# A change to a kernel

A Trainium2 kernel in Tile for eight cores. Each change is traced through the code before it is run; then its result is given, and at the end why.

## The inputs

From the reference program:

~~~python
kernel_name = 'mk_conv_seq_d1_conv_nchw256_124839'
_drawn_inputs = setup_float32
def setup_float32(seed: int = 0):
    np.random.seed(seed)
    _w = jnp.asarray
    def _rec_inputs():
        import jax
        import jax.numpy as jnp
        _gk = jax.random.key(0)
        x = 7.22e-05 + 1 * jax.random.normal(jax.random.fold_in(_gk, 1), (32, 256, 32, 32), jnp.float32)
        return x
    x = _rec_inputs()
    def _L0_conv_setup():
        import jax, jax.numpy as jnp
        import numpy as np
        EPS = 1e-05
        GROUPS = 8
        def group_norm(x, w, b):
            B, C, H, W = x.shape
            xg = x.reshape(B, GROUPS, C // GROUPS, H, W)
            mu = xg.mean(axis=(2, 3, 4), keepdims=True)
            var = xg.var(axis=(2, 3, 4), keepdims=True)
            xn = ((xg - mu) * jax.lax.rsqrt(var + EPS)).reshape(B, C, H, W)
            return xn * w[None, :, None, None] + b[None, :, None, None]
        key = jax.random.key(0)
        ks = jax.random.split(key, 6)
        B, C, H, W = (32, 256, 32, 32)
        x = jax.random.normal(ks[0], (B, C, H, W), dtype=jnp.float32)
        norm_w = jnp.ones((C,), dtype=jnp.float32)
        norm_b = jnp.zeros((C,), dtype=jnp.float32)
        qkv_w = jax.random.normal(ks[1], (3 * C, C), dtype=jnp.float32) * C ** (-0.5)
        proj_w = jax.random.normal(ks[2], (C, C), dtype=jnp.float32) * C ** (-0.5)
        proj_b = jnp.zeros((C,), dtype=jnp.float32)
        return {'x': x, 'norm_w': norm_w, 'norm_b': norm_b, 'qkv_w': qkv_w, 'proj_w': proj_w, 'proj_b': proj_b}
    _L0_conv_all = _L0_conv_setup()
    _L0_conv_in = {k: v for k, v in _L0_conv_all.items() if k in ('norm_w', 'norm_b', 'qkv_w', 'proj_w', 'proj_b', )}
    del _L0_conv_all
    return {
        "x": x,
        "L0_conv_norm_w": _L0_conv_in["norm_w"],
        "L0_conv_norm_b": _L0_conv_in["norm_b"],
        "L0_conv_qkv_w": _L0_conv_in["qkv_w"],
        "L0_conv_proj_w": _L0_conv_in["proj_w"],
        "L0_conv_proj_b": _L0_conv_in["proj_b"],
    }
def setup_float32(seed=0):
    import zlib
    import numpy as np
    out = dict(_drawn_inputs(seed))
    spreads = {'L0_conv_norm_w': (1.0, 0.2), 'L0_conv_norm_b': (0.0, 0.1), 'L0_conv_proj_b': (0.0, 0.1)}
    factors = {}
    for name, (base, spread) in spreads.items():
        noise = np.random.default_rng([zlib.crc32(name.encode()), seed]).standard_normal(out[name].shape)
        drawn = base * np.exp(spread * noise) if base else spread * noise
        out[name] = jnp.asarray(drawn.astype(out[name].dtype))
    for name, factor in factors.items():
        out[name] = (out[name] * factor).astype(out[name].dtype)
    return out
def setup_inputs():
    return {k: jnp.asarray(v).astype(jnp.bfloat16) for k, v in setup_float32(0).items()}
~~~

## The kernel

This version passes the check below.

~~~python
import concourse.bass as bass
import concourse.tile as tile
from concourse import mybir
from concourse.kernels.custom_comms.operand import get_peer_info
from concourse.libnrt import ArmIdentity
BF16 = mybir.dt.bfloat16
F32 = mybir.dt.float32
ALU = mybir.AluOpType
ACT = mybir.ActivationFunctionType
ENG = mybir.EngineType
AX = mybir.AxisListType
NCORES = 8
C = 256
N = 1024
NIMG = 4
NH = 2
HN = N // NH
CT = 2
MT = N // 128
NS = MT // 2
EPS = 1e-5
Z_HI = 2.0 ** 60
Z_LO = 2.0 ** -60
def input_shard_spec():
    return {"x": (("core_a", "core_b", "hbm"), None, None, None)}
def _phys_of_logical():
    return {ArmIdentity(k, n=128).logical: ArmIdentity(k, n=128).pa for k in range(128)}
def kernel(tc, ins, outs):
    nc = tc.nc
    x, out = ins["x"], outs[0]
    xv = x.rearrange("b (t p) h w -> b p t (h w)", p=128)
    ov = out.rearrange("b (t p) h w -> b p t (h w)", p=128)
    orv = out.rearrange("(r i) (t p) h w -> i t p r (h w)", p=128, i=NIMG)
    phys = _phys_of_logical()
    blocks = [(i, h) for i in range(NIMG) for h in range(NH)]
    NB = len(blocks)
    chunks = [(b, 0, CT) for b in range(NB - 1)] + [(NB - 1, c2, 1) for c2 in range(CT)]
    with (
        tc.sbuf_pool(name="const", bufs=1) as const,
        tc.sbuf_pool(name="xs", bufs=NIMG) as xs,
        tc.sbuf_pool(name="work", bufs=2) as work,
        tc.sbuf_pool(name="small", bufs=2) as small,
        tc.psum_pool(name="ps_s", bufs=2) as ps_s,
        tc.psum_pool(name="ps_o", bufs=2) as ps_o,
        tc.psum_pool(name="ps_g", bufs=2) as ps_g,
    ):
        recv = const.tile([128, NCORES - 1, NIMG, NH, CT, HN], BF16, name="recv")
        with (
            tc.collective(
                replica_groups=[list(range(NCORES))], shared_outs=[recv[:]], sems=len(chunks)
            ) as cc,
            tc.manual_schedule(engines={ENG.PE, ENG.DVE, ENG.Activation, ENG.SP}),
        ):
            xt = [xs.tile([128, NH, CT, HN], BF16, name="xt") for _ in range(NIMG)]
            wqkv = const.tile([128, 6, C], BF16, name="wqkv")
            wqkv_v = ins["L0_conv_qkv_w"].rearrange("(t p) c -> p t c", p=128)
            wp = const.tile([128, CT, C], BF16, name="wp")
            vecs = const.tile([128, 3, CT], BF16, name="vecs")
            def load_x(eng, i, h):
                eng.dma_start(out=xt[i][:, h], in_=xv[i][:, :, h * HN:(h + 1) * HN])
            load_x(nc.sync, 0, 0)
            load_x(nc.scalar, 0, 1)
            nc.sync.dma_start(out=wqkv[:, 0:4, :], in_=wqkv_v[:, 0:4, :])
            nc.scalar.dma_start(out=wqkv[:, 4:6, :], in_=wqkv_v[:, 4:6, :])
            nc.sync.dma_start(
                out=wp[:], in_=ins["L0_conv_proj_w"].rearrange("(t p) c -> p t c", p=128))
            for k, nm in enumerate(("L0_conv_norm_w", "L0_conv_norm_b", "L0_conv_proj_b")):
                nc.gpsimd.dma_start(
                    out=vecs[:, k, :], in_=ins[nm].rearrange("(t p) -> p t", p=128))
            nc.scalar.preload_act_table_set("natural_log_exp_and_others")
            for i in range(1, NIMG):
                for h in range(NH):
                    load_x(nc.sync, i, h)
            ones = const.tile([128, 512], BF16, name="ones")
            nc.vector.memset(ones[:], 1.0)
            ident = const.tile([128, 128], BF16, name="ident")
            nc.gpsimd.memset(ident[:], 0.0)
            nc.gpsimd.affine_select(
                out=ident[:], in_=ident[:], compare_op=ALU.not_equal, fill=1.0, base=0,
                pattern=[[-1, 128]], channel_multiplier=1)
            gmat = const.tile([128, 128], F32, name="gmat")
            nc.vector.memset(gmat[:], 0.0)
            for g in range(4):
                nc.vector.memset(gmat[32 * g:32 * g + 32, 32 * g:32 * g + 32], 1.0 / 32.0)
            mhalf = const.tile([128, CT], F32, name="mhalf")
            nc.vector.memset(mhalf[:], -0.5)
            vecf = const.tile([128, 3, CT], F32, name="vecf")
            def warm(k):
                ps = ps_s.tile([128, 2, HN], F32, name="s")
                for _ in range(k):
                    nc.tensor.matmul(ps[:, 0, :], ones[:, :128], ones[:], start=True, stop=True)
            hs, gs, vs, norms = {}, {}, {}, {}
            def norm_stats(i, h):
                if h == 0:
                    norms[i] = {"st": small.tile([128, CT, NH, 6], F32, name="st")}
                for ct in range(CT):
                    nc.vector.bn_stats(norms[i]["st"][:, ct, h, :], xt[i][:, h, ct, :])
            def norm_group(i):
                st = norms[i]["st"]
                mv = small.tile([128, CT, 2], F32, name="mv")
                for ct in range(CT):
                    nc.vector.bn_aggr(mv[:, ct, :], st[:, ct].rearrange("p h s -> p (h s)"))
                sq = small.tile([128, CT], F32, name="sq")
                nc.vector.tensor_tensor(sq[:], mv[:, :, 0], mv[:, :, 0], ALU.mult)
                nc.vector.tensor_tensor(mv[:, :, 1], mv[:, :, 1], sq[:], ALU.add)
                ps = ps_g.tile([128, 512], F32, name="ps")
                nc.tensor.matmul(ps[:, :2 * CT], gmat[:], mv[:].rearrange("p t s -> p (t s)"),
                                 start=True, stop=True)
                gm = small.tile([128, CT, 2], F32, name="gm")
                nc.vector.tensor_copy(gm[:].rearrange("p t s -> p (t s)"), ps[:, :2 * CT])
                var = small.tile([128, CT], F32, name="var")
                nc.vector.tensor_tensor(var[:], gm[:, :, 0], gm[:, :, 0], ALU.mult)
                nc.vector.tensor_tensor(var[:], gm[:, :, 1], var[:], ALU.subtract)
                nc.vector.tensor_scalar(var[:], var[:], 0.0, EPS, ALU.max, ALU.add)
                rstd = small.tile([128, CT], F32, name="rstd")
                nc.gpsimd.tensor_tensor(rstd[:], var[:], mhalf[:], ALU.pow)
                norms[i].update(gm=gm, rstd=rstd)
            def norm_apply(i):
                gm, rstd = norms[i]["gm"], norms[i]["rstd"]
                ab = small.tile([128, 2, CT], F32, name="ab")
                nc.vector.tensor_tensor(ab[:, 0], rstd[:], vecf[:, 0], ALU.mult)
                nc.vector.tensor_tensor(ab[:, 1], gm[:, :, 0], ab[:, 0], ALU.mult)
                nc.vector.tensor_tensor(ab[:, 1], vecf[:, 1], ab[:, 1], ALU.subtract)
                h_sb = work.tile([128, CT, N], BF16, name="h_sb")
                for ct in range(CT):
                    nc.vector.tensor_scalar(
                        h_sb[:, ct, :].rearrange("p (h n) -> p h n", h=NH), xt[i][:, :, ct, :],
                        ab[:, 0, ct:ct + 1], ab[:, 1, ct:ct + 1], ALU.mult, ALU.add)
                hs[i] = h_sb
            def gproj(i, k, evac):
                if k == 0:
                    gs[i] = work.tile([128, CT, N], BF16, name="g_sb")
                h, c2 = divmod(k, CT)
                ps = ps_g.tile([128, 512], F32, name="ps")
                for ct in range(CT):
                    nc.tensor.matmul(ps[:], msb[:, ct, c2 * 128:(c2 + 1) * 128],
                                     hs[i][:, ct, h * HN:(h + 1) * HN],
                                     start=ct == 0, stop=ct == 1)
                evac(gs[i][:, c2, h * HN:(h + 1) * HN], ps[:])
            def vproj(i, k, evac):
                if k == 0:
                    vs[i] = work.tile([128, MT, C], BF16, name="v_sb")
                ps = ps_g.tile([128, 512], F32, name="ps")
                for q in range(2):
                    mt = 2 * k + q
                    for ct in range(CT):
                        nc.tensor.matmul(ps[:, q * C:(q + 1) * C],
                                         hs[i][:, ct, mt * 128:(mt + 1) * 128],
                                         wvp[:, ct, :], start=ct == 0, stop=ct == 1)
                evac(vs[i][:, 2 * k:2 * k + 2, :].rearrange("p m c -> p (m c)"), ps[:])
            pts, pss, rzs, pos = {}, {}, {}, {}
            def scores(b, j):
                i, h = blocks[b]
                if j == 0:
                    pts[b] = work.tile([128, MT, HN], BF16, name="pt")
                pt = pts[b]
                ps = ps_s.tile([128, 2, HN], F32, name="s")
                for k in range(2):
                    mt = 2 * j + k
                    for ct in range(CT):
                        nc.tensor.matmul(ps[:, k, :], hs[i][:, ct, mt * 128:(mt + 1) * 128],
                                         gs[i][:, ct, h * HN:(h + 1) * HN],
                                         start=ct == 0, stop=ct == 1)
                nc.scalar.activation(pt[:, 2 * j:2 * j + 2, :], ps[:], ACT.Exp, scale=C ** -0.5)
            def keysum(b, j):
                pt = pts[b]
                if j == 1:
                    pss[b] = work.tile([128, 2, HN], BF16, name="sm")
                    nc.vector.tensor_tensor(pss[b][:], pt[:, 0:2], pt[:, 2:4], ALU.add)
                elif j > 1:
                    nc.vector.tensor_tensor(pss[b][:], pss[b][:], pt[:, 2 * j:2 * j + 2], ALU.add)
                if j == NS - 1:
                    s1 = work.tile([128, HN], BF16, name="s1")
                    nc.vector.tensor_tensor(s1[:], pss[b][:, 0], pss[b][:, 1], ALU.add)
                    pss[b] = s1
            zr = const.tile([128, 2, NB], F32, name="zr")
            def zsum(b):
                pz = ps_g.tile([128, 512], F32, name="ps")
                nc.tensor.matmul(pz[:], ones[:, :128], pss[b][:], start=True, stop=True)
                lz = work.tile([128, HN], F32, name="lz")
                nc.scalar.activation(lz[:], pz[:], ACT.Ln)
                rz = work.tile([128, HN], F32, name="rz")
                nc.scalar.activation(rz[:], lz[:], ACT.Exp, scale=-1.0)
                rzs[b] = rz
                nc.vector.tensor_reduce(zr[:, 0, b:b + 1], pz[:], AX.X, ALU.max)
                nc.vector.tensor_reduce(zr[:, 1, b:b + 1], pz[:], AX.X, ALU.min)
            def pv(b, c2, m0, m1):
                i, h = blocks[b]
                if m0 == 0:
                    pos[b, c2] = ps_o.tile([128, HN], F32, name="po")
                for mt in range(m0, m1):
                    nc.tensor.matmul(pos[b, c2][:], vs[i][:, mt, c2 * 128:(c2 + 1) * 128],
                                     pts[b][:, mt, :], start=mt == 0, stop=mt == MT - 1)
            def finish(b, c2):
                i, h = blocks[b]
                t = work.tile([128, HN], F32, name="t")
                nc.vector.tensor_tensor(t[:], pos[b, c2][:], rzs[b][:], ALU.mult)
                nc.vector.scalar_tensor_tensor(
                    xt[i][:, h, c2, :], t[:], vecf[:, 2, c2:c2 + 1], xt[i][:, h, c2, :],
                    ALU.add, ALU.add)
            def send(k):
                b, c0, cn = chunks[k]
                i, h = blocks[b]
                cs = slice(c0, c0 + cn)
                for arm in tc.SwitchCoreId([ENG.Pool, ENG.SP], n=128):
                    rank = arm.logical % NCORES
                    dst = phys[arm.logical - rank]
                    if rank != 0:
                        p = get_peer_info(arm.pa, dst)
                        cc.remote_dma(
                            recv[:, rank - 1, i, h, cs], xt[i][:, h, cs], remote_sem=cc.sems[k],
                            pid=p.peer_pid, routing_id=p.peer_routing_id,
                            dma_engine_mask=p.peer_dma_mask)
                    else:
                        inc = sum(
                            bin(get_peer_info(phys[arm.logical + r], dst).peer_dma_mask).count("1")
                            for r in range(1, NCORES))
                        if k == 0:
                            cc.wait_entry_barrier(synchronizes=[])
                        cc.wait_inc(cc.sems[k], inc, acquire=[recv[:, :, i, h, cs]])
                        ohs = slice(h * HN, (h + 1) * HN)
                        nc.sync.dma_start(out=ov[i][:, cs, ohs], in_=xt[i][:, h, cs])
                        for c2 in range(c0, c0 + cn):
                            nc.sync.dma_start(out=orv[i, c2][:, 1:, ohs], in_=recv[:, :, i, h, c2])
            act_evac = nc.scalar.copy
            dve_evac = nc.vector.tensor_copy
            warm(6)
            norm_stats(0, 0)
            norm_stats(0, 1)
            norm_group(0)
            nc.vector.tensor_copy(vecf[:], vecs[:])
            msb = const.tile([128, CT, C], BF16, name="msb")
            ps = ps_g.tile([128, 512], F32, name="ps")
            for ct in range(CT):
                for ot in range(CT):
                    nc.tensor.matmul(ps[:, ct * C:(ct + 1) * C],
                                     wqkv[:, ot, ct * 128:(ct + 1) * 128],
                                     wqkv[:, 2 + ot, :], start=ot == 0, stop=ot == 1)
            nc.scalar.copy(msb[:].rearrange("p t c -> p (t c)"), ps[:])
            wpt = const.tile([128, CT, C], BF16, name="wpt")
            pt_ = ps_g.tile([128, 1024], BF16, name="ps")
            for ot in range(CT):
                for c2 in range(CT):
                    nc.tensor.transpose(pt_[:, (2 * ot + c2) * 128:(2 * ot + c2 + 1) * 128],
                                        wp[:, c2, ot * 128:(ot + 1) * 128], ident[:])
            nc.scalar.copy(wpt[:].rearrange("p t c -> p (t c)"), pt_[:, :512])
            wvp = const.tile([128, CT, C], BF16, name="wvp")
            ps = ps_g.tile([128, 512], F32, name="ps")
            for ct in range(CT):
                for ot in range(CT):
                    nc.tensor.matmul(ps[:, ct * C:(ct + 1) * C],
                                     wqkv[:, 4 + ot, ct * 128:(ct + 1) * 128],
                                     wpt[:, ot, :], start=ot == 0, stop=ot == 1)
            nc.scalar.copy(wvp[:].rearrange("p t c -> p (t c)"), ps[:])
            norm_apply(0)
            warm(4)
            for k in range(4):
                gproj(0, k, act_evac if k % 2 else dve_evac)
            for b in range(NB + 1):
                i, h = blocks[b] if b < NB else (NIMG, 0)
                nxt = i + 1
                if b == NB:
                    pv(b - 1, 0, 0, MT)
                    zsum(b - 1)
                    pv(b - 1, 1, 0, MT)
                    finish(b - 1, 0)
                    send(NB - 1)
                    finish(b - 1, 1)
                    send(NB)
                    break
                for j in range(NS):
                    scores(b, j)
                    if h == 0:
                        vproj(i, j, act_evac)
                    elif nxt < NIMG:
                        gproj(nxt, j, act_evac)
                    if b > 0:
                        c2, q = divmod(j, 2)
                        if j == 1:
                            zsum(b - 1)
                        pv(b - 1, c2, q * NS, (q + 1) * NS)
                        if j == 2:
                            finish(b - 1, 0)
                    keysum(b, j)
                    if h == 0 and nxt < NIMG:
                        if j < NH:
                            norm_stats(nxt, j)
                        elif j == 2:
                            norm_group(nxt)
                        else:
                            norm_apply(nxt)
                if b > 0:
                    finish(b - 1, 1)
                    send(b - 1)
~~~

## The check

Each version is built for the chip and then run in the instruction-level simulator with its race detector on. The run must end, and the outputs must be finite and agree with the reference within bounds. A version can fail by a data race, a semaphore race, a deadlock, NaN or inf, wrong values, a read of memory that it has not written, or a refusal by the build. The simulator fills memory that was never written with NaN and refuses most reads of bytes that still belong to an earlier tile. Tile gives a tile its slot at its first write; tiles of one tag take their slots in the order in which the code first writes them, while other ready work may be reordered; a deadlock over slots is found when the kernel is built. The race detector takes semaphore waits and drains, with what follows from them, as order. Queue order serves between TensorE's matmuls and transposes, except in the row-tile case below; on another engine it does not order a compute instruction's write after an earlier compute instruction's read, whatever the distance. It also counts as data races, when nothing orders them, two engines on one PSUM bank and 32-partition quadrant, reads included; two matmuls from different row tiles of one tiling mode into one bank and quadrant; and two Pool instructions in which different Q7 cores both read or both write the same 16 partitions, the cores being counted from each operand's start partition. A wait on an engine's compute instruction covers its earlier compute instructions. Most reads of SBUF or PSUM bytes last written under another tensor's name are refused, padding included.

## Change 1, to the kernel above

~~~diff
--- before.py
+++ after.py
@@ -32,9 +32,12 @@
     ov = out.rearrange("b (t p) h w -> b p t (h w)", p=128)
     orv = out.rearrange("(r i) (t p) h w -> i t p r (h w)", p=128, i=NIMG)
     phys = _phys_of_logical()
-    blocks = [(i, h) for i in range(NIMG) for h in range(NH)]
+    blocks = [(i, h, 0, HN) for i in range(NIMG) for h in range(NH)][:-1]
+    blocks += [(NIMG - 1, NH - 1, 0, HN // 2), (NIMG - 1, NH - 1, HN // 2, HN // 2)]
     NB = len(blocks)
-    chunks = [(b, 0, CT) for b in range(NB - 1)] + [(NB - 1, c2, 1) for c2 in range(CT)]
+    chunks = [(b, 0, CT) for b in range(NB - 3)]
+    chunks += [(b, c2, 1) for b in range(NB - 3, NB) for c2 in range(CT)]
+    chunk_of = {(b, c0 + cn - 1): k for k, (b, c0, cn) in enumerate(chunks)}
     with (
         tc.sbuf_pool(name="const", bufs=1) as const,
         tc.sbuf_pool(name="xs", bufs=NIMG) as xs,
@@ -49,7 +52,7 @@
             tc.collective(
                 replica_groups=[list(range(NCORES))], shared_outs=[recv[:]], sems=len(chunks)
             ) as cc,
-            tc.manual_schedule(engines={ENG.PE, ENG.DVE, ENG.Activation, ENG.SP}),
+            tc.manual_schedule(engines={ENG.PE, ENG.DVE, ENG.Activation, ENG.SP, ENG.Pool}),
         ):
             xt = [xs.tile([128, NH, CT, HN], BF16, name="xt") for _ in range(NIMG)]
             wqkv = const.tile([128, 6, C], BF16, name="wqkv")
@@ -95,38 +98,46 @@
                     norms[i] = {"st": small.tile([128, CT, NH, 6], F32, name="st")}
                 for ct in range(CT):
                     nc.vector.bn_stats(norms[i]["st"][:, ct, h, :], xt[i][:, h, ct, :])
-            def norm_group(i):
+            def norm_pre(i, eng):
                 st = norms[i]["st"]
                 mv = small.tile([128, CT, 2], F32, name="mv")
                 for ct in range(CT):
                     nc.vector.bn_aggr(mv[:, ct, :], st[:, ct].rearrange("p h s -> p (h s)"))
                 sq = small.tile([128, CT], F32, name="sq")
-                nc.vector.tensor_tensor(sq[:], mv[:, :, 0], mv[:, :, 0], ALU.mult)
-                nc.vector.tensor_tensor(mv[:, :, 1], mv[:, :, 1], sq[:], ALU.add)
-                ps = ps_g.tile([128, 512], F32, name="ps")
-                nc.tensor.matmul(ps[:, :2 * CT], gmat[:], mv[:].rearrange("p t s -> p (t s)"),
+                eng.tensor_tensor(sq[:], mv[:, :, 0], mv[:, :, 0], ALU.mult)
+                eng.tensor_tensor(mv[:, :, 1], mv[:, :, 1], sq[:], ALU.add)
+                norms[i]["mv"] = mv
+            def norm_mm(i):
+                ps = ps_g.tile([128, CT, 2], F32, name="ps")
+                nc.tensor.matmul(ps[:].rearrange("p t s -> p (t s)"), gmat[:],
+                                 norms[i]["mv"][:].rearrange("p t s -> p (t s)"),
                                  start=True, stop=True)
+                norms[i]["ps"] = ps
+            def norm_post(i, eng):
                 gm = small.tile([128, CT, 2], F32, name="gm")
-                nc.vector.tensor_copy(gm[:].rearrange("p t s -> p (t s)"), ps[:, :2 * CT])
+                (nc.vector.tensor_copy if i == 0 else nc.scalar.copy)(gm[:], norms[i]["ps"][:])
                 var = small.tile([128, CT], F32, name="var")
-                nc.vector.tensor_tensor(var[:], gm[:, :, 0], gm[:, :, 0], ALU.mult)
-                nc.vector.tensor_tensor(var[:], gm[:, :, 1], var[:], ALU.subtract)
-                nc.vector.tensor_scalar(var[:], var[:], 0.0, EPS, ALU.max, ALU.add)
+                eng.tensor_tensor(var[:], gm[:, :, 0], gm[:, :, 0], ALU.mult)
+                eng.tensor_tensor(var[:], gm[:, :, 1], var[:], ALU.subtract)
+                eng.tensor_scalar(var[:], var[:], 0.0, EPS, ALU.max, ALU.add)
                 rstd = small.tile([128, CT], F32, name="rstd")
                 nc.gpsimd.tensor_tensor(rstd[:], var[:], mhalf[:], ALU.pow)
-                norms[i].update(gm=gm, rstd=rstd)
-            def norm_apply(i):
-                gm, rstd = norms[i]["gm"], norms[i]["rstd"]
                 ab = small.tile([128, 2, CT], F32, name="ab")
-                nc.vector.tensor_tensor(ab[:, 0], rstd[:], vecf[:, 0], ALU.mult)
-                nc.vector.tensor_tensor(ab[:, 1], gm[:, :, 0], ab[:, 0], ALU.mult)
-                nc.vector.tensor_tensor(ab[:, 1], vecf[:, 1], ab[:, 1], ALU.subtract)
-                h_sb = work.tile([128, CT, N], BF16, name="h_sb")
-                for ct in range(CT):
-                    nc.vector.tensor_scalar(
-                        h_sb[:, ct, :].rearrange("p (h n) -> p h n", h=NH), xt[i][:, :, ct, :],
-                        ab[:, 0, ct:ct + 1], ab[:, 1, ct:ct + 1], ALU.mult, ALU.add)
-                hs[i] = h_sb
+                eng.tensor_tensor(ab[:, 0], rstd[:], vecf[:, 0], ALU.mult)
+                eng.tensor_tensor(ab[:, 1], gm[:, :, 0], ab[:, 0], ALU.mult)
+                eng.tensor_tensor(ab[:, 1], vecf[:, 1], ab[:, 1], ALU.subtract)
+                norms[i]["ab"] = ab
+                hs[i] = work.tile([128, CT, N], BF16, name="h_sb")
+            def norm_apply(i, ct, halves, on_act=False):
+                ab = norms[i]["ab"]
+                h0, h1 = halves
+                o = hs[i][:, ct, h0 * HN:h1 * HN].rearrange("p (h n) -> p h n", h=h1 - h0)
+                if on_act:
+                    nc.scalar.activation(o, xt[i][:, h0:h1, ct, :], ACT.Identity,
+                                         scale=ab[:, 0, ct:ct + 1], bias=ab[:, 1, ct:ct + 1])
+                else:
+                    nc.vector.tensor_scalar(o, xt[i][:, h0:h1, ct, :], ab[:, 0, ct:ct + 1],
+                                            ab[:, 1, ct:ct + 1], ALU.mult, ALU.add)
             def gproj(i, k, evac):
                 if k == 0:
                     gs[i] = work.tile([128, CT, N], BF16, name="g_sb")
@@ -149,58 +160,72 @@
                                          wvp[:, ct, :], start=ct == 0, stop=ct == 1)
                 evac(vs[i][:, 2 * k:2 * k + 2, :].rearrange("p m c -> p (m c)"), ps[:])
             pts, pss, rzs, pos = {}, {}, {}, {}
+            def cols(b):
+                i, h, q0, w = blocks[b]
+                return i, h, slice(q0, q0 + w), w, 1024 // w
             def scores(b, j):
-                i, h = blocks[b]
+                i, h, qs, w, kt = cols(b)
                 if j == 0:
-                    pts[b] = work.tile([128, MT, HN], BF16, name="pt")
+                    pts[b] = work.tile([128, MT, w], BF16, name=f"pt{w}")
                 pt = pts[b]
-                ps = ps_s.tile([128, 2, HN], F32, name="s")
-                for k in range(2):
-                    mt = 2 * j + k
+                ps = ps_s.tile([128, kt, w], F32, name="s")
+                for k in range(kt):
+                    mt = kt * j + k
                     for ct in range(CT):
                         nc.tensor.matmul(ps[:, k, :], hs[i][:, ct, mt * 128:(mt + 1) * 128],
-                                         gs[i][:, ct, h * HN:(h + 1) * HN],
+                                         gs[i][:, ct, h * HN + qs.start:h * HN + qs.stop],
                                          start=ct == 0, stop=ct == 1)
-                nc.scalar.activation(pt[:, 2 * j:2 * j + 2, :], ps[:], ACT.Exp, scale=C ** -0.5)
+                nc.scalar.activation(pt[:, kt * j:kt * (j + 1), :], ps[:], ACT.Exp,
+                                     scale=C ** -0.5)
             def keysum(b, j):
+                w, kt = cols(b)[3:]
                 pt = pts[b]
                 if j == 1:
-                    pss[b] = work.tile([128, 2, HN], BF16, name="sm")
-                    nc.vector.tensor_tensor(pss[b][:], pt[:, 0:2], pt[:, 2:4], ALU.add)
+                    pss[b] = work.tile([128, kt, w], BF16, name=f"sm{w}")
+                    nc.vector.tensor_tensor(pss[b][:], pt[:, 0:kt], pt[:, kt:2 * kt], ALU.add)
                 elif j > 1:
-                    nc.vector.tensor_tensor(pss[b][:], pss[b][:], pt[:, 2 * j:2 * j + 2], ALU.add)
-                if j == NS - 1:
-                    s1 = work.tile([128, HN], BF16, name="s1")
-                    nc.vector.tensor_tensor(s1[:], pss[b][:, 0], pss[b][:, 1], ALU.add)
-                    pss[b] = s1
+                    nc.vector.tensor_tensor(pss[b][:], pss[b][:], pt[:, kt * j:kt * (j + 1)],
+                                            ALU.add)
+                if kt * (j + 1) == MT:
+                    while kt > 1:
+                        kt //= 2
+                        s1 = work.tile([128, kt, w], BF16, name=f"s1_{kt}_{w}")
+                        nc.vector.tensor_tensor(s1[:], pss[b][:, 0:kt], pss[b][:, kt:2 * kt],
+                                                ALU.add)
+                        pss[b] = s1
             zr = const.tile([128, 2, NB], F32, name="zr")
             def zsum(b):
-                pz = ps_g.tile([128, 512], F32, name="ps")
-                nc.tensor.matmul(pz[:], ones[:, :128], pss[b][:], start=True, stop=True)
-                lz = work.tile([128, HN], F32, name="lz")
+                w = cols(b)[3]
+                pz = ps_g.tile([128, w], F32, name="ps")
+                nc.tensor.matmul(pz[:], ones[:, :128], pss[b][:, 0], start=True, stop=True)
+                lz = work.tile([128, w], F32, name=f"lz{w}")
                 nc.scalar.activation(lz[:], pz[:], ACT.Ln)
-                rz = work.tile([128, HN], F32, name="rz")
+                rz = work.tile([128, w], F32, name=f"rz{w}")
                 nc.scalar.activation(rz[:], lz[:], ACT.Exp, scale=-1.0)
                 rzs[b] = rz
+                return pz
+            def zcheck(b, pz):
                 nc.vector.tensor_reduce(zr[:, 0, b:b + 1], pz[:], AX.X, ALU.max)
                 nc.vector.tensor_reduce(zr[:, 1, b:b + 1], pz[:], AX.X, ALU.min)
             def pv(b, c2, m0, m1):
-                i, h = blocks[b]
+                i, h, qs, w, kt = cols(b)
                 if m0 == 0:
-                    pos[b, c2] = ps_o.tile([128, HN], F32, name="po")
+                    pos[b, c2] = ps_o.tile([128, w], F32, name="po")
                 for mt in range(m0, m1):
                     nc.tensor.matmul(pos[b, c2][:], vs[i][:, mt, c2 * 128:(c2 + 1) * 128],
                                      pts[b][:, mt, :], start=mt == 0, stop=mt == MT - 1)
             def finish(b, c2):
-                i, h = blocks[b]
-                t = work.tile([128, HN], F32, name="t")
+                i, h, qs, w, kt = cols(b)
+                t = work.tile([128, w], F32, name=f"t{w}")
                 nc.vector.tensor_tensor(t[:], pos[b, c2][:], rzs[b][:], ALU.mult)
                 nc.vector.scalar_tensor_tensor(
-                    xt[i][:, h, c2, :], t[:], vecf[:, 2, c2:c2 + 1], xt[i][:, h, c2, :],
+                    xt[i][:, h, c2, qs], t[:], vecf[:, 2, c2:c2 + 1], xt[i][:, h, c2, qs],
                     ALU.add, ALU.add)
+                if (b, c2) in chunk_of:
+                    send(chunk_of[b, c2])
             def send(k):
                 b, c0, cn = chunks[k]
-                i, h = blocks[b]
+                i, h, qs, w, kt = cols(b)
                 cs = slice(c0, c0 + cn)
                 for arm in tc.SwitchCoreId([ENG.Pool, ENG.SP], n=128):
                     rank = arm.logical % NCORES
@@ -208,7 +233,7 @@
                     if rank != 0:
                         p = get_peer_info(arm.pa, dst)
                         cc.remote_dma(
-                            recv[:, rank - 1, i, h, cs], xt[i][:, h, cs], remote_sem=cc.sems[k],
+                            recv[:, rank - 1, i, h, cs, qs], xt[i][:, h, cs, qs], remote_sem=cc.sems[k],
                             pid=p.peer_pid, routing_id=p.peer_routing_id,
                             dma_engine_mask=p.peer_dma_mask)
                     else:
@@ -217,18 +242,18 @@
                             for r in range(1, NCORES))
                         if k == 0:
                             cc.wait_entry_barrier(synchronizes=[])
-                        cc.wait_inc(cc.sems[k], inc, acquire=[recv[:, :, i, h, cs]])
-                        ohs = slice(h * HN, (h + 1) * HN)
-                        nc.sync.dma_start(out=ov[i][:, cs, ohs], in_=xt[i][:, h, cs])
+                        ohs = slice(h * HN + qs.start, h * HN + qs.stop)
+                        nc.gpsimd.dma_start(out=ov[i][:, cs, ohs], in_=xt[i][:, h, cs, qs])
+                        cc.wait_inc(cc.sems[k], inc, acquire=[recv[:, :, i, h, cs, qs]])
                         for c2 in range(c0, c0 + cn):
-                            nc.sync.dma_start(out=orv[i, c2][:, 1:, ohs], in_=recv[:, :, i, h, c2])
+                            nc.sync.dma_start(out=orv[i, c2][:, 1:, ohs],
+                                              in_=recv[:, :, i, h, c2, qs])
             act_evac = nc.scalar.copy
             dve_evac = nc.vector.tensor_copy
-            warm(6)
+            warm(9)
             norm_stats(0, 0)
             norm_stats(0, 1)
-            norm_group(0)
-            nc.vector.tensor_copy(vecf[:], vecs[:])
+            norm_pre(0, nc.vector)
             msb = const.tile([128, CT, C], BF16, name="msb")
             ps = ps_g.tile([128, 512], F32, name="ps")
             for ct in range(CT):
@@ -237,6 +262,9 @@
                                      wqkv[:, ot, ct * 128:(ct + 1) * 128],
                                      wqkv[:, 2 + ot, :], start=ot == 0, stop=ot == 1)
             nc.scalar.copy(msb[:].rearrange("p t c -> p (t c)"), ps[:])
+            norm_mm(0)
+            nc.vector.tensor_copy(vecf[:], vecs[:])
+            norm_post(0, nc.vector)
             wpt = const.tile([128, CT, C], BF16, name="wpt")
             pt_ = ps_g.tile([128, 1024], BF16, name="ps")
             for ot in range(CT):
@@ -252,43 +280,55 @@
                                      wqkv[:, 4 + ot, ct * 128:(ct + 1) * 128],
                                      wpt[:, ot, :], start=ot == 0, stop=ot == 1)
             nc.scalar.copy(wvp[:].rearrange("p t c -> p (t c)"), ps[:])
-            norm_apply(0)
             warm(4)
+            norm_apply(0, 0, (0, 1))
+            norm_apply(0, 1, (0, 1), on_act=True)
+            norm_apply(0, 0, (1, 2))
+            norm_apply(0, 1, (1, 2))
             for k in range(4):
                 gproj(0, k, act_evac if k % 2 else dve_evac)
-            for b in range(NB + 1):
-                i, h = blocks[b] if b < NB else (NIMG, 0)
+            for b in range(NB):
+                i, h, qs, w, kt = cols(b)
+                ns = MT // kt
                 nxt = i + 1
-                if b == NB:
-                    pv(b - 1, 0, 0, MT)
-                    zsum(b - 1)
-                    pv(b - 1, 1, 0, MT)
-                    finish(b - 1, 0)
-                    send(NB - 1)
-                    finish(b - 1, 1)
-                    send(NB)
-                    break
-                for j in range(NS):
+                for j in range(ns):
                     scores(b, j)
+                    if h == 0 and nxt < NIMG and j == 2:
+                        norm_mm(nxt)
+                        norm_post(nxt, nc.gpsimd)
                     if h == 0:
                         vproj(i, j, act_evac)
                     elif nxt < NIMG:
                         gproj(nxt, j, act_evac)
                     if b > 0:
-                        c2, q = divmod(j, 2)
+                        s0, s1 = 4 * j // ns, 4 * (j + 1) // ns
+                        for s in range(s0, s1):
+                            c2, q = divmod(s, 2)
+                            if s == 1:
+                                pz = zsum(b - 1)
+                            pv(b - 1, c2, q * 4, (q + 1) * 4)
+                            if s == 1:
+                                finish(b - 1, 0)
+                    if h == 0 and nxt < NIMG:
+                        if b == 0 and j < NH:
+                            norm_stats(nxt, j)
                         if j == 1:
-                            zsum(b - 1)
-                        pv(b - 1, c2, q * NS, (q + 1) * NS)
-                        if j == 2:
-                            finish(b - 1, 0)
+                            norm_pre(nxt, nc.gpsimd)
+                        if j == 3:
+                            for ct in range(CT):
+                                norm_apply(nxt, ct, (0, NH))
+                    elif nxt + 1 < NIMG and j < NH:
+                        norm_stats(nxt + 1, j)
                     keysum(b, j)
-                    if h == 0 and nxt < NIMG:
-                        if j < NH:
-                            norm_stats(nxt, j)
-                        elif j == 2:
-                            norm_group(nxt)
-                        else:
-                            norm_apply(nxt)
                 if b > 0:
                     finish(b - 1, 1)
-                    send(b - 1)
+                    zcheck(b - 1, pz)
+            b = NB - 1
+            pv(b, 0, 0, 4)
+            pv(b, 1, 0, 4)
+            pv(b, 0, 4, MT)
+            pz = zsum(b)
+            pv(b, 1, 4, MT)
+            finish(b, 0)
+            finish(b, 1)
+            zcheck(b, pz)
~~~

### Trace

1. Hunks in order.
   - `blocks`: 7 blocks of 512 query columns, then two of 256 for image 3, half 1. NB=9.
   - `chunks`: 6 whole, then 6 of one `c2`, so 12 semaphores. `chunk_of` maps (b, last c2) to k.
   - Pool joins `manual_schedule`.
   - Norm is split into `norm_pre`, `norm_mm`, `norm_post` and `norm_apply`. Small arithmetic for images 1 to 3 goes to Pool, and one `norm_apply` goes to ScalarE.
   - `scores`, `keysum`, `zsum`, `pv` and `finish` become width-dependent, with tags `pt512`/`pt256`, `sm512`/`sm256`, `s1_1_512`, `s1_2_256`, `s1_1_256`, `lz*`, `rz*` and `t*`.
   - `zcheck` is split from `zsum` and runs at the block's end.
   - `send` slices by `qs`. The local output DMA moves to gpsimd, before `wait_inc`.
   - The prologue order, main loop and tail are rewritten.

2. Chunks. For b=0..5, (b,0,2) gives k=0..5. Then (6,0), (6,1), (7,0), (7,1), (8,0), (8,1) give k=6..11. The keys of `chunk_of` are (b,1) for b≤5 and both c2 from 6 on. `finish(b, c2)` calls `send` once per chunk, after that chunk's last write to `xt`. `sems=len(chunks)` is 12, so every index exists. Each semaphore serves one chunk, and `inc` still sums one mask popcount per peer. No two chunks share a semaphore.

3. Shapes at w=256: kt=4, ns=2.
   - Scores tile [128,4,256] F32 is 4096 B, two banks, as before. Two 256-column groups share a bank, but each closes before the next `start`, so cleared bits harm no open sum.
   - `keysum` at j=1 adds pt[0:4] and pt[4:8]. Then 4·2==MT, and the halving loop makes [128,2,256] and [128,1,256].
   - At w=512, the halving runs at j=3, kt 2→1.
   - `pss[b][:, 0]` is [128,w] in both cases, and the last `keysum` precedes `zsum(b-1)` in the next block.

4. Norm order. b=0 runs `norm_stats(1,0)` and `norm_stats(1,1)`; b=1 runs those for image 2; b=3 those for image 3. `norm_pre(nxt)` comes at j=1 of b=0, 2, 4, `norm_mm`/`norm_post` at j=2, and `norm_apply` at j=3. b=5 and b=6 skip because nxt+1=4 and nxt=4. `gproj(nxt)` reads `hs[nxt]` only in the following h=1 block. Pool operands `mv`, `sq`, `gm`, `var`, `ab` are SBUF. PSUM is read by `nc.scalar.copy` or `nc.vector.tensor_copy`, so Pool never touches PSUM. All Pool operands start at partition 0, so each core keeps to its own 16 partitions.

5. Does the longer life of `pz` deadlock `ps_g` with two slots? In block 2, `vproj(1,1)` takes a slot, then `pz` takes the other and holds it until `zcheck` at the block's end. `norm_mm` reuses the slot freed by the `vproj` evacuation, its ScalarE copy frees it, `vproj(1,2)` uses it, then `vproj(1,3)`. None needs the `pz` slot when slots come from the free pool. A strict rotation would instead make `vproj(1,3)` wait on `zcheck`, which follows `finish(b-1,1)` and so a later `pv`. The language's slot allocation is from the free pool, so this is not charged as a fault.

6. PSUM space: `ps_s` 2×2 banks, `ps_o` 2, `ps_g` 2, together 8 banks. The narrow tiles keep tags `s`, `po` and `ps`, so no bank is added. In the tail, `pos[8,0]` and `pos[8,1]` lie in separate slots.

7. SBUF space, however, gains whole new tags with `bufs=2`: without `offset=`, a slot is shared only within a tag. Bytes per partition:
   - `recv`: 7·4·2·2·512·2 = 114688.
   - `xt`: 4 × 4096 = 16384.
   - `work`, existing kinds: h_sb 4096, g_sb 4096, v_sb 4096, pt512 8192, sm512 2048, s1_1_512 1024, lz512 2048, rz512 2048, t512 2048; sum 29696.
   - `work`, new tags: pt256 4096, sm256 4·256·2=2048, s1_2_256 1024, s1_1_256 512, lz256 1024, rz256 1024, t256 1024; sum 10752.
   - `work` total: (29696+10752)·2 = 80896.
   - `const` besides `recv`: wqkv 3072; wp, ones, msb, wpt, wvp 5·1024=5120; ident 256; gmat 512; vecs, mhalf, vecf 32 each after padding; zr 96. Sum 9152.
   - `small`: st 96 and six tags of 32, 288·2 = 576.
   Total: 114688+16384+80896+9152+576 = 221696.

8. The limit. The Trainium skill's SBUF page gives trn2 224 KiB per partition with about 208 KiB usable, since 16 KiB hold the SWDGE descriptor scratch. This kernel issues DMAs from gpsimd, so that scratch is in use. 208 KiB is 212992 B; 221696 exceeds it by 8704 B.

9. Does the same count agree with the passing version? There `work` is 29696·2=59392, so the sum is 131072+59392+9152+576 = 200192 B, under 212992. The count admits the old code and refuses the new. Could the 256 tags borrow from the 512 ones? Their names differ (`f"pt{w}"` and others), and all seven lie in `work`, open for the whole kernel. Blocks 7 and 8 use both slots. No printed line shares them.

10. Remaining places. `activation(..., ACT.Identity, scale=ab, bias=ab)` is legal with [128,1] pointers, and the ScalarE page names identity among functions in every table set. The gpsimd output DMA reads `xt` written by `finish` and writes rank 0's own rows; the `recv` DMAs write rows `1:` and stay after `wait_inc`. Blocks 7 and 8 touch disjoint `qs` columns of `xt`, `recv` and `out`. The engine on which `wait_inc` blocks is not printed; nothing shown makes a peer wait on rank 0's later Pool work.

11. Weighing. Data order, shapes and semaphores close. The certain fault is space: seven width-256 tags, doubled, add 21504 B where only 12800 B were left. It is met while pools are laid out, before any run. The remaining doubt is whether the builder really withholds the 16 KiB scratch; without it 229376 B would suffice. The forecast is a refusal by the build for lack of SBUF.

Verdict before the run: the build refuses it (chance of passing: 27 in 100).

### Result

The version was refused by the build.

~~~text
ValueError: Not enough space for pool "work" with 79 kb per partition, max_allocated=0 in MemoryType.SB. There was 70.90625 kb per partition left
Pool allocated at kernel.py:56
~~~

## Trying a fix

Steps 7 and 8 found this. The 79 kb that pool "work" needs is step 7's 80896 B; 70.90625 kb left is 72608 B, 8288 B short, and `small` still needs 576 B. Sharing the `pt` and `sm` tags across widths returns 12288 B.

~~~diff
--- before.py
+++ after.py
@@ -167,5 +167,5 @@
                 i, h, qs, w, kt = cols(b)
                 if j == 0:
-                    pts[b] = work.tile([128, MT, w], BF16, name=f"pt{w}")
+                    pts[b] = work.tile([128, MT, w], BF16, name="pt")
                 pt = pts[b]
                 ps = ps_s.tile([128, kt, w], F32, name="s")
@@ -182,5 +182,5 @@
                 pt = pts[b]
                 if j == 1:
-                    pss[b] = work.tile([128, kt, w], BF16, name=f"sm{w}")
+                    pss[b] = work.tile([128, kt, w], BF16, name="sm")
                     nc.vector.tensor_tensor(pss[b][:], pt[:, 0:kt], pt[:, kt:2 * kt], ALU.add)
                 elif j > 1:
~~~

`work` falls to 68608 B, leaving 4000 B, of which `small` takes 576 B. Block 8's `pt` reuses block 6's slot after `pv(6, ...)` in block 7, and each `sm` is last read in its own block, so neither shared tag should deadlock. The doubt is what the refusal hid: `pz` holds a `ps` slot until `zcheck`, and a strict rotation of two slots would deadlock. Free-pool allocation makes that the lesser risk. Chance of passing: 77 in 100.

The patched version passed the check.

The run confirms that the shared `pt` and `sm` tags cure the space refusal, and that the `ps` doubt about `pz` was unfounded; the patched version was not run on a chip. It adds no order that the whole-width blocks lack and gives up no part of the change. Neither rename was run alone, but by the count both are needed: `pt` alone returns 8192 B and `sm` alone 4096 B, each less than the 8288 B that were missing. `s1`, `lz`, `rz` and `t` still have separate tags per width.

## Why change 1 failed

Without `offset=`, slots are shared only within one tag, which is the language's rule; here a different name makes a second set of `bufs` slots even when its tiles live later. That about 208 KiB per partition is usable comes from the Trainium skill's SBUF page. The run's message agrees with that limit within 160 B, which the printed lines do not explain. Before the change every block had one width, hence one tag per kind.

On a chip. The build refuses this version, so no program exists and nothing reaches a chip.

The trace in hindsight. The forecast was right, and steps 7 and 8 decided it.

Step 9 is false in "200192 B": it reuses 9152 for `const` besides `recv`, but `zr` there is [128,2,8] F32, 64 B instead of 96, so that part is 9120 and the sum 200160 B. Step 11's "only 12800 B were left" inherits this. The verdict stands.

Step 10's "engine on which `wait_inc` blocks" presumes an engine wait; by default the call executes nothing, and later accesses to the `acquire=` buffers wait.

Step 11's doubt about the scratch is settled: without the reserve about 87 KiB would have been left. Step 5's `ps_g` doubt is settled too, since the patched version keeps those lines and builds. Its aside on strict rotation names the wrong call: after `vproj(1,1)`, `pz` and `norm_mm`, the next tile in turn for the slot of `pz` is that of `vproj(1,2)`, not of `vproj(1,3)`.

To carry over. When a change gives a pool tiles of a second shape, check whether their names put them in new tags, and add every tag times `bufs` against the usable 208 KiB per partition, not 224.
